# Layer-0 tensor-engine schedule: placement of the second-half transposes of each pair's first batch, and finer waits in the third-weight products

A Trainium2 kernel in raw Bass, reviewed for correctness before it was run.

## The reference

~~~python
import numpy as np
import jax
import jax.numpy as jnp
def _softmax(x, axis=-1):
    return jax.nn.softmax(x, axis=axis)
def _gelu(x):
    return jax.nn.gelu(x, approximate=True)
def _silu(x):
    return jax.nn.silu(x)
def _sigmoid(x):
    return jax.nn.sigmoid(x)
def _layernorm(x, axis=-1, eps=1e-05):
    m = jnp.mean(x, axis=axis, keepdims=True)
    v = jnp.var(x, axis=axis, keepdims=True)
    return (x - m) / jnp.sqrt(v + eps)
def _scatter_add(tgt, idx, src, axis=0):
    return tgt.at[idx].add(src)
def _segment_sum(src, seg, n):
    return jax.ops.segment_sum(src, seg, n)
kernel_name = 'mk_adj_resnorm_d2_adj_r2_282e44'
def setup_inputs(seed: int=0):
    np.random.seed(seed)
    _w = jnp.asarray
    def _rec_inputs():
        import jax
        import jax.numpy as jnp
        _gk = jax.random.key(seed)
        x = -0.0002928 + 1 * jax.random.normal(jax.random.fold_in(_gk, 1), (8, 1024, 128), jnp.float32)
        _a = jax.random.bernoulli(jax.random.fold_in(_gk, 2), 0.00390625, (1024, 1024))
        _a = jnp.logical_or(_a, jnp.swapaxes(_a, -1, -2))
        _a = jnp.logical_or(_a, jnp.eye(1024, dtype=bool))
        _af = _a.astype(jnp.float32)
        _af = _af * jax.random.uniform(jax.random.fold_in(_gk, 3), (1024, 1024), jnp.float32, 0.05, 1)
        adj = _af
        return (x, adj)
    x, adj = _rec_inputs()
    def _L0_gnn_setup():
        import jax, jax.numpy as jnp
        import numpy as np
        N = 2048
        NFEAT, NHID, NCLASS = (128, 256, 128)
        B = 4
        def _slconv(x, adj, S, W):
            support = jnp.einsum('bnf,fh->bnh', x, W)
            weighting = adj * S
            return jnp.einsum('nm,bmh->bnh', weighting, support)
        key = jax.random.key(seed)
        ks = jax.random.split(key, 6)
        x = jax.random.normal(ks[0], (B, N, NFEAT), dtype=jnp.float32)
        adj = jax.random.uniform(ks[1], (N, N), dtype=jnp.float32)
        S = jnp.ones((N, N), dtype=jnp.float32)
        W1 = jax.random.normal(ks[2], (NFEAT, NHID), dtype=jnp.float32) / np.sqrt(NFEAT)
        W2 = jax.random.normal(ks[3], (NHID, 2 * NHID), dtype=jnp.float32) / np.sqrt(NHID)
        W3 = jax.random.normal(ks[4], (2 * NHID, NCLASS), dtype=jnp.float32) / np.sqrt(2 * NHID)
        return {'x': x, 'adj': adj, 'S': S, 'W1': W1, 'W2': W2, 'W3': W3}
    _L0_gnn_all = _L0_gnn_setup()
    _L0_gnn_in = {k: v for k, v in _L0_gnn_all.items() if k in ('W1', 'W2', 'W3')}
    del _L0_gnn_all
    def _L1_gnn_setup():
        import jax, jax.numpy as jnp
        import numpy as np
        B, T, D, H = (64, 1024, 128, 128)
        MAX_SKIP = 4
        def _lstm_last(Wih, Whh, bih, bhh, xs):
            N, _, Hd = xs.shape
            bias = bih + bhh
            def step(carry, x_t):
                h, c = carry
                g = x_t @ Wih.T + h @ Whh.T + bias
                i, f, gg, o = jnp.split(g, 4, axis=-1)
                c = jax.nn.sigmoid(f) * c + jax.nn.sigmoid(i) * jnp.tanh(gg)
                h = jax.nn.sigmoid(o) * jnp.tanh(c)
                return ((h, c), None)
            init = (jnp.zeros((N, Hd), xs.dtype), jnp.zeros((N, Hd), xs.dtype))
            (h_last, _), _ = jax.lax.scan(step, init, jnp.swapaxes(xs, 0, 1))
            return h_last
        key = jax.random.key(seed)
        ks = jax.random.split(key, 8)
        s = 0.05
        x = jax.random.normal(ks[0], (B, T, D), jnp.float32)
        adj = jax.random.uniform(ks[1], (T, T), jnp.float32) / T
        Wg0 = jax.random.normal(ks[2], (D, H), jnp.float32) * s
        bg0 = jnp.zeros((H,), jnp.float32)
        Wg1 = jax.random.normal(ks[3], (H, H), jnp.float32) * s
        bg1 = jnp.zeros((H,), jnp.float32)
        Wih = jax.random.normal(ks[4], (MAX_SKIP, 4 * H, H), jnp.float32) * s
        Whh = jax.random.normal(ks[5], (MAX_SKIP, 4 * H, H), jnp.float32) * s
        bih = jax.random.normal(ks[6], (MAX_SKIP, 4 * H), jnp.float32) * s
        bhh = jax.random.normal(ks[7], (MAX_SKIP, 4 * H), jnp.float32) * s
        return dict(x=x, adj=adj, Wg0=Wg0, bg0=bg0, Wg1=Wg1, bg1=bg1, Wih=Wih, Whh=Whh, bih=bih, bhh=bhh)
    _L1_gnn_all = _L1_gnn_setup()
    _L1_gnn_in = {k: v for k, v in _L1_gnn_all.items() if k in ('Wg0', 'bg0', 'Wg1', 'bg1', 'Wih', 'Whh', 'bih', 'bhh')}
    del _L1_gnn_all
    return {'x': x, 'adj': adj, 'L0_gnn_W1': _L0_gnn_in['W1'], 'L0_gnn_W2': _L0_gnn_in['W2'], 'L0_gnn_W3': _L0_gnn_in['W3'], 'L1_gnn_Wg0': _L1_gnn_in['Wg0'], 'L1_gnn_bg0': _L1_gnn_in['bg0'], 'L1_gnn_Wg1': _L1_gnn_in['Wg1'], 'L1_gnn_bg1': _L1_gnn_in['bg1'], 'L1_gnn_Wih': _L1_gnn_in['Wih'], 'L1_gnn_Whh': _L1_gnn_in['Whh'], 'L1_gnn_bih': _L1_gnn_in['bih'], 'L1_gnn_bhh': _L1_gnn_in['bhh']}
def reference(x, adj, L0_gnn_W1, L0_gnn_W2, L0_gnn_W3, L1_gnn_Wg0, L1_gnn_bg0, L1_gnn_Wg1, L1_gnn_bg1, L1_gnn_Wih, L1_gnn_Whh, L1_gnn_bih, L1_gnn_bhh):
    import jax
    import jax.numpy as jnp
    def _L0_gnn_ref(x, adj, S, W1, W2, W3):
        import jax, jax.numpy as jnp
        import numpy as np
        N = 2048
        NFEAT, NHID, NCLASS = (128, 256, 128)
        B = 4
        def _slconv(x, adj, S, W):
            support = jnp.einsum('bnf,fh->bnh', x, W)
            weighting = adj * S
            return jnp.einsum('nm,bmh->bnh', weighting, support)
        h = jax.nn.relu(_slconv(x, adj, S, W1))
        h = jax.nn.relu(_slconv(h, adj, S, W2))
        return _slconv(h, adj, S, W3)
    def _L1_gnn_ref(x, adj, Wg0, bg0, Wg1, bg1, Wih, Whh, bih, bhh):
        import jax, jax.numpy as jnp
        import numpy as np
        B, T, D, H = (64, 1024, 128, 128)
        MAX_SKIP = 4
        def _lstm_last(Wih, Whh, bih, bhh, xs):
            N, _, Hd = xs.shape
            bias = bih + bhh
            def step(carry, x_t):
                h, c = carry
                g = x_t @ Wih.T + h @ Whh.T + bias
                i, f, gg, o = jnp.split(g, 4, axis=-1)
                c = jax.nn.sigmoid(f) * c + jax.nn.sigmoid(i) * jnp.tanh(gg)
                h = jax.nn.sigmoid(o) * jnp.tanh(c)
                return ((h, c), None)
            init = (jnp.zeros((N, Hd), xs.dtype), jnp.zeros((N, Hd), xs.dtype))
            (h_last, _), _ = jax.lax.scan(step, init, jnp.swapaxes(xs, 0, 1))
            return h_last
        h = jax.nn.relu(jnp.einsum('ts,bsh->bth', adj, x @ Wg0 + bg0))
        h = jax.nn.relu(jnp.einsum('ts,bsh->bth', adj, h @ Wg1 + bg1))
        Bv, Tv, Hd = h.shape
        for p in range(1, MAX_SKIP + 1):
            nw = Tv // p
            wins = h[:, :nw * p, :].reshape(Bv * nw, p, Hd)
            last = _lstm_last(Wih[p - 1], Whh[p - 1], bih[p - 1], bhh[p - 1], wins)
            idx = jnp.arange(nw) * p + (p - 1)
            h = h.at[:, idx, :].set(last.reshape(Bv, nw, Hd))
        return h
    x = _layernorm(x + _L0_gnn_ref(x, adj, adj, L0_gnn_W1, L0_gnn_W2, L0_gnn_W3), axis=-1)
    x = _layernorm(x + _L1_gnn_ref(x, adj, L1_gnn_Wg0, L1_gnn_bg0, L1_gnn_Wg1, L1_gnn_bg1, L1_gnn_Wih, L1_gnn_Whh, L1_gnn_bih, L1_gnn_bhh), axis=-1)
    return x
_drawn_inputs = setup_inputs
def setup_inputs(seed=0):
    import zlib
    import numpy as np
    out = dict(_drawn_inputs(seed))
    spreads = {'L1_gnn_bg0': (0.0, 0.1), 'L1_gnn_bg1': (0.0, 0.487)}
    factors = {'L1_gnn_Whh': 8.0, 'L1_gnn_bih': 3.003, 'L1_gnn_bhh': 3.059}
    for name, (base, spread) in spreads.items():
        noise = np.random.default_rng([zlib.crc32(name.encode()), seed]).standard_normal(out[name].shape)
        drawn = base * np.exp(spread * noise) if base else spread * noise
        out[name] = jnp.asarray(drawn.astype(out[name].dtype))
    for name, factor in factors.items():
        out[name] = (out[name] * factor).astype(out[name].dtype)
    return out
~~~

## The kernel before

This version passed the check below.

Parts that the change does not touch are left out, as marked.

~~~python
from collections import namedtuple
from contextlib import ExitStack
import numpy as np
import concourse.bass as bass
import concourse.mybir as mybir
F32 = mybir.dt.float32
F32R = mybir.dt.float32r
I32 = mybir.dt.int32
ALU = mybir.AluOpType
ACT = mybir.ActivationFunctionType
P = 128
BANK = 512
BANKS = 8
HI, LO = 0, 1
EPS = 1e-5
NEWTON = 3
LN_STEPS = 2 + 3 + 3 * NEWTON
SKIPS = 4
GI, GF, GG, GO = range(4)
def build(nc, x, adj_t, w1, w2, w3, wg0, bg0, wg1, bg1, wih_t, whh_t, bih, bhh, out):
    B, N, F = x.shape
    H1, H2 = w1.shape[1], w2.shape[1]
    MT = N // P
    HALVES = N // BANK
    K2, K3 = H1 // P, H2 // P
    PAIRS = B // 2
    G4 = SKIPS * P
    assert F == P and HALVES == 2 and w3.shape[1] == F and wih_t.shape == (SKIPS, F, 4 * F)
    ctx = ExitStack()
    with ctx:
# ... lines 31 to 39 left out
        KB = 1024
# ... lines 41 to 47 left out
        h1 = sb("h1", [P, 2, MT, H1], F32R, big_at + 8 * KB)
        h2 = sb("h2", [P, 2, K3, N], F32R, big_at)
        adj_raw = sb("adj_raw", [P, MT, N], F32, big_at)
        lw = sb("lw", [P, 2, 2 * SKIPS - 1, G4], F32R, big_at)
        rowsum = sb("rowsum", [P, N], F32R, big_at + 28 * KB)
        r2_at = place(16 * KB)
        y2 = sb("y2", [P, 2, K2, N], F32R, r2_at)
        s3t = sb("s3t", [P, N], F32, r2_at)
        w0_raw = sb("w0_raw", [P, H1 + K2 * H2 + K3 * F], F32, r2_at)
        tile_sum = sb("tile_sum", [P, N], F32, r2_at + 4 * N)
        z = sb("z", [P, 2, N], F32R, r2_at)
        hs_at = r2_at + 8 * KB
        HTW = N + 2
        h0 = sb("h0", [P, 2, N], F32R, hs_at)
        r3_at = place(16 * KB)
        s3 = sb("s3", [P, 2, MT, 2, F], F32R, r3_at)
        w0_at = place(4 * 2 * (H1 + K2 * H2 + K3 * F))
        w1s = sb("w1s", [P, 2, H1], F32R, w0_at)
        w2s = sb("w2s", [P, 2, K2, H2], F32R, w0_at + 8 * H1)
        w3s = sb("w3s", [P, K3, 2, F], F32R, w0_at + 8 * (H1 + K2 * H2))
        lw_raw_at = place(4 * (2 * SKIPS - 1) * G4 + 64)
        lw_raw = sb("lw_raw", [P, 2 * SKIPS - 1, G4], F32, lw_raw_at)
# ... lines 70 to 83 left out
        brow = sb("brow", [P, 2, F], F32R)
        ident_f = sb("ident_f", [P, P], F32)
        ident = sb("ident", [P, P], F32R)
        ones = sb("ones", [P, P], F32R)
# ... lines 88 to 95 left out
        ps = ctx.enter_context(nc.psum_tensor("ps", [P, BANKS, BANK], F32))
        def sem(name):
            return ctx.enter_context(nc.semaphore(name))
# ... lines 99 to 111 left out
        adj_used = sem("adj_used")
        a_mm, a_hi, a_lo = sem("a_mm"), sem("a_hi"), sem("a_lo")
        a_ln = sem("a_ln")
        b_mm, b_hi, b_lo = sem("b_mm"), sem("b_hi"), sem("b_lo")
# ... lines 116 to 131 left out
        out_done = sem("out_done")
        A1, P1, A2, P2, P3, A3 = HALVES, MT * H1 // BANK, HALVES * K2, HALVES * K3, 2 * HALVES, MT // 2
        A_MM = A1 + P1 + A2 + P2 + P3
        A_LO = A_MM + 1
        A_MM_PAIR, A_LO_PAIR = 2 * A_MM + A3, 2 * A_LO + A3
        A_HI = A_LO - HALVES
        A_HI_PAIR = 2 * A_HI
        A_PRE = 1 + MT + 2
        W1_AT = 5
        H2_UNIT, S3_UNIT, TURNED = 0, 1, 2
        TAIL_UNITS = ([(H2_UNIT, 0, g) for g in range(K3)] + [(H2_UNIT, 1, 0), (H2_UNIT, 1, 1), (S3_UNIT, 0, 0), (H2_UNIT, 1, 2), (H2_UNIT, 1, 3),
                      (TURNED, 0, 0), (S3_UNIT, 1, 0), (TURNED, 1, 0)])
        assert K3 == 4 and len(TAIL_UNITS) == P2 + P3
        def tail_unit(j, *unit):
            return j * A_MM + A1 + P1 + A2 + TAIL_UNITS.index(unit)
        assert A_MM_PAIR % BANKS == 0
        def a_lo_of(q):
            if q < 0:
                return a_lo_of(q + A_MM_PAIR) - A_LO_PAIR
            if q >= 2 * A_MM:
                return 2 * A_LO + (q - 2 * A_MM) + 1
            j, r = divmod(q, A_MM)
            return j * A_LO + r + 1 + (r >= A1 + P1 + A2)
        LW = 2 * SKIPS - 1
        B_PRE = MT
        ADDED = 7
        B_MM = 8
        GB = 6
# ... lines 160 to 164 left out
        X, Y, Z = 0, 1, 2
# ... lines 166 to 174 left out
        SLOT = [step(Y, 1, 0), ("stats", 3), ("adj_x", 0, 0, 8), ("ahead",), step(X, 3, 0),
# ... lines 176 to 181 left out
        DRAIN = [("adj_x", 0, 0, 4), step(Y, 1, 0, held=True), step(X, 3, 0), ("adj_x", 0, 4, 8),
# ... lines 183 to 187 left out
        LAST = [step(Z, 1, 0), step(Y, 3, 1, back=2, held=True), step(Z, 1, 0, BANK),
# ... lines 189 to 196 left out
        SLOTS = B + 1
# ... lines 198 to 231 left out
        CELL_STEPS = (2, 4)
        PER_SLOT = {
# ... lines 234 to 242 left out
        AHEAD = {k: [sum(f(m) for m in range(n)) for n in range(SLOTS + 1)] for k, f in PER_SLOT.items()}
        LOOP0 = 3
        TURNS = (B - 1 - LOOP0) // 2
        PER_TURN = {k: v[LOOP0 + 2] - v[LOOP0] for k, v in AHEAD.items()}
        assert PER_TURN["gate"] % GB == 0
        FIN_PRE = 2
# ... lines 249 to 272 left out
                at = len(steps_of(slot - back))
        def needs(slot, k):
            u = steps_of(slot)[k]
            if u.s > 0:
                return before(slot, k, lambda v, b: b + v.back == u.back
                              and (v.p, v.s, v.w0) == (u.p, u.s - 1, u.w0))
            if u.p == 1:
                return None
            return before(slot, k, lambda v, b: b + v.back == u.back and (v.p, v.s) == (u.p - 1, u.p - 2))
        def span(u, n=None):
            at = u.w0 % BANK
            return slice(at, at + (n or u.n))
        def h_in(slot, back):
            return ht_last if slot - back == B - 1 else ht[:, :, (slot - back) % 2, :]
        def gates_in(stream):
            return gates_last if stream == Z else gates[:, stream]
        def hstep_in(stream):
            return hstep_last if stream == Z else hstep[:, :, stream]
        def place_before(slot, k):
            u = steps_of(slot)[k]
            return before(slot, k, lambda v, b: v.stream == u.stream and span(v).start < span(u).stop
                          and span(u).start < span(v).stop)
        def columns(u, nw):
            first = u.w0 * u.p + u.s
            return slice(first, first + u.p * (nw - 1) + 1, u.p)
        def loop_slot_steps_match():
            for slot in (LOOP0, LOOP0 + 1):
                for k in range(len(steps_of(slot))):
                    assert needs(slot, k) == needs(slot + 2, k)
        loop_slot_steps_match()
        def whh(p):
            return SKIPS + p - 2
        def f32(ap):
            return ap.bitcast(F32)
        block = ctx.enter_context(nc.Block())
        @block.sync
        def _(sp):
            for m in range(MT):
                if m == 1:
                    sp.dma_start(xb[:, 0], x[0].rearrange("(t p) c -> p t c", p=P)).then_inc(x0_in, 16)
                if m == W1_AT:
                    sp.dma_start(w0_raw[:, 0:H1], w1).then_inc(w1_in, 16)
                sp.dma_start(square[:, m, :], adj_t[m * P:(m + 1) * P, :]).then_inc(adj_in[m], 16)
            sp.dma_start(w0_raw[:, H1:H1 + K2 * H2].rearrange("p (k g) -> p k g", k=K2),
                         w2.rearrange("(k p) g -> p k g", p=P)).then_inc(w0_in, 16)
            sp.dma_start(w0_raw[:, H1 + K2 * H2:].rearrange("p (k g) -> p k g", k=K3),
                         w3.rearrange("(k p) g -> p k g", p=P)).then_inc(w0_in, 16)
            for b in range(1, B):
                sp.dma_start(xb[:, b], x[b].rearrange("(t p) c -> p t c", p=P)).then_inc(xr_in, 16)
            for k, small in enumerate((wg0, wg1, bg0, bg1)):
                sp.dma_start(wg_raw[:, k, :], small).then_inc(lw_in, 16)
            sp.dma_start(lb_raw[:, 0, :], bih).then_inc(lw_in, 16)
            sp.dma_start(lb_raw[:, 1, :], bhh).then_inc(lw_in, 16)
            sp.dma_start(lw_raw[:, 0:SKIPS, :], wih_t.rearrange("s f g -> f s g")).then_inc(lw_in, 16)
            sp.dma_start(lw_raw[:, SKIPS:, :], whh_t[1:].rearrange("s f g -> f s g")).then_inc(lw_in, 16)
            sp.wait_ge(a_mm, PAIRS * A_MM_PAIR - A3)
            for m in range(MT):
                sp.dma_start(adj_raw[:, m, :], adj_t[m * P:(m + 1) * P, :]).then_inc(adj_in[m], 16)
            with sp.Fori(0, B - 1) as b:
                sp.wait_ge(out_ready, b + 1)
                sp.dma_start(out[bass.ds(b, 1)].rearrange("b (t p) c -> p (b t) c", p=P),
                             xb[:, bass.ds(b, 1)].rearrange("p b t c -> p (b t) c")
                             ).then_inc(out_done, 16)
            for v, done in ((0, (out_ready, B)), (1, (half_ready, 1))):
                sp.wait_ge(*done)
                sp.dma_start(out[B - 1].rearrange("(t p) c -> p t c", p=P)[:, 4 * v:4 * v + 4, :],
                             xb[:, B - 1, 4 * v:4 * v + 4, :]).then_inc(out_done, 16)
            sp.wait_ge(out_done, 16 * (B + 1))
        @block.gpsimd
        def _(pool):
            nc.gpsimd.memset(ident_f[:], 1.0).then_inc(eye_set, 1)
            pool.wait_ge(eye_set, 1)
            nc.gpsimd.affine_select(out=ident_f[:], in_=ident_f[:], compare_op=ALU.is_equal, fill=0.0,
                                    base=0, pattern=[[-1, P]], channel_multiplier=1).then_inc(eye_set, 1)
        @block.tensor
        def _(pe):
            def product(dst, stat, mov, start, stop):
                pe.matmul(dst, stat(HI), mov(HI), start=start, stop=False)
                pe.matmul(dst, stat(HI), mov(LO), start=False, stop=False)
                return pe.matmul(dst, stat(LO), mov(HI), start=False, stop=stop)
            def adj_by(dst, src, half, m0=0, m1=MT, tile_ready=None):
                for m in range(m0, m1):
                    if tile_ready is not None:
                        tile_ready(m)
                    last = product(dst, lambda i: src(i, m),
                                   lambda i: adj[:, i, m, half * BANK:(half + 1) * BANK], m == 0, m == MT - 1)
                return last
            def pair_products(it, first=False):
                waited = [-A_PRE]
                def lo_reached(n):
                    if n > waited[0]:
                        waited[0] = n
                        pe.wait_ge(a_lo, it * A_LO_PAIR + (A_PRE + n))
                def bank_free(q):
                    lo_reached(a_lo_of(q - BANKS))
                for j in range(2):
                    q = j * A_MM
                    if j == 1:
                        lo_reached(a_lo_of(A1 + P1 + A2 - 1) + 1)
                    elif first:
                        lo_reached(1 - A_PRE)
                    if first and j == 0:
                        for m in range(MT):
                            lo_reached(1 + (m + 1) + (m >= W1_AT) - A_PRE)
                            for half in range(HALVES):
                                last = product(ps[:, half, :], lambda i: node[:, i, m * P:(m + 1) * P],
                                               lambda i: adj[:, i, m, half * BANK:(half + 1) * BANK],
                                               m == 0, m == MT - 1)
                                if m == MT - 1:
                                    last.then_inc(a_mm, 1)
                        q += HALVES
                    else:
                        for half in range(HALVES):
                            bank_free(q)
                            adj_by(ps[:, q % BANKS, :], lambda i, m: node[:, i, m * P:(m + 1) * P],
                                   half).then_inc(a_mm, 1)
                            q += 1
                    lo_reached(0)
                    per = BANK // H1
                    for u in range(P1):
                        bank_free(q)
                        lo_reached(a_lo_of(j * A_MM + u * per * P // BANK))
                        for t in range(per):
                            nt = (u * per + t) * P
                            last = product(ps[:, q % BANKS, t * H1:(t + 1) * H1],
                                           lambda i: y1[:, i, nt:nt + P], lambda i: w1s[:, i, :], True, True)
                        last.then_inc(a_mm, 1)
                        q += 1
                    h1_unit = j * A_MM + A1
                    for half in range(HALVES):
                        for k in range(K2):
                            bank_free(q)
                            def h1_ready(m):
                                lo_reached(a_lo_of(h1_unit + m // per))
                            adj_by(ps[:, q % BANKS, :], lambda i, m: h1[:, i, m, k * P:(k + 1) * P], half,
                                   tile_ready=h1_ready if half == 0 and k == 0 else None).then_inc(a_mm, 1)
                            q += 1
                    y2_unit = h1_unit + P1
                    def turn_half(half):
                        q = tail_unit(j, TURNED, half, 0)
                        bank_free(q)
                        lo_reached(a_lo_of(tail_unit(j, S3_UNIT, half, 0)))
                        for t in range(4):
                            nt = (4 * half + t) * P
                            last = pe.transpose(ps[:, q % BANKS, t * F:(t + 1) * F], s3t[:, nt:nt + P], ident_f[:])
                        last.then_inc(a_mm, 1)
                    for what, half, g in TAIL_UNITS:
                        cols = slice(half * BANK, (half + 1) * BANK)
                        if what == H2_UNIT:
                            bank_free(q)
                            lo_reached(a_lo_of(y2_unit + (half + 1) * K2 - 1))
                            for k in range(K2):
                                last = product(ps[:, q % BANKS, :], lambda i: w2s[:, i, k, g * P:(g + 1) * P],
                                               lambda i: y2[:, i, k, cols], k == 0, k == K2 - 1)
                            last.then_inc(a_mm, 1)
                        elif what == S3_UNIT:
                            bank_free(q)
                            lo_reached(a_lo_of(tail_unit(j, H2_UNIT, half, K3 - 1)))
                            for k in range(K3):
                                last = product(ps[:, q % BANKS, :], lambda i: w3s[:, k, i, :],
                                               lambda i: h2[:, i, k, cols], k == 0, k == K3 - 1)
                            last.then_inc(a_mm, 1)
                        elif (j, half) != (1, 1):
                            turn_half(half)
                        q += 1
                for m in range(MT):
                    if m == 1:
                        turn_half(1)
                    lo_reached(a_lo_of(tail_unit(1, TURNED, m // 4, 0)))
                    for u in range(A3):
                        if m == 0:
                            bank_free(q + u)
                        for t in range(2):
                            nt = (2 * u + t) * P
                            dst = ps[:, (q + u) % BANKS, 2 * t * F:(2 * t + 2) * F]
                            for a, b in ((HI, HI), (HI, LO), (LO, HI)):
                                last = pe.matmul(dst, adj[:, a, m, nt:nt + P],
                                                 s3[:, b, m, :, :].rearrange("p j c -> p (j c)"),
                                                 start=(m == 0 and t == 0 and (a, b) == (HI, HI)),
                                                 stop=(m == MT - 1 and a == LO), skip_group_check=True)
                        if m == MT - 1:
                            last.then_inc(a_mm, 1)
                    if m < MT - 1:
                        last.then_inc(adj_used, 1)
            pe.wait_ge(eye_set, 2)
            pair_products(0, first=True)
            with pe.Fori(1, PAIRS) as it:
                pair_products(it)
            def bias_product(dst, stat, mov, start):
                return pe.matmul(dst, stat, mov, start=start, stop=True)
            def pe_slot(slot, turn):
                waited = [-1]
                def lo_reached(n):
                    if n > waited[0]:
                        waited[0] = n
                        pe.wait_ge(b_lo, ahead("lo", slot, turn, B_PRE + n))
                def bank_free(r):
                    if r >= 2:
                        lo_reached(b_lo_of(slot, r - 2))
                    elif slot == 0 and r == 1:
                        pe.wait_ge(a_lo, A_PRE + PAIRS * A_LO_PAIR)
                    elif slot >= 2:
                        pe.wait_ge(fin_add, ahead("fin", slot, turn, FIN_PRE + r - 1))
                def mm_unit(r):
                    return ps[:, GB + r % 2, :]
                if slot == 0:
                    pe.wait_ge(a_lo, A_PRE + PAIRS * A_LO_PAIR - 1)
                if 0 < slot < B:
                    lo_reached(0)
                k, gate, n_fin, begun = 0, 0, 0, False
                for item in items(slot):
                    if isinstance(item, Step) or item[0] == "ahead":
                        u = steps_of(slot)[k]
                        if slot == 1 and k == 0:
                            pe.wait_ge(lw_lo, LW)
                        if u.p == 1:
                            lo_reached(0)
                        cols = columns(u, u.n)
                        src = h0 if u.p == 1 else h_in(slot, u.back)
                        names = gates_of(u.s)
                        reads = needs(slot, k)
                        def gate_bank(a):
                            return ps[:, (AHEAD["gate"][slot] + gate + a) % GB, 0:u.n]
                        def gate_bank_free(a):
                            n = gate + a + 1 - GB
                            if AHEAD["gate"][slot] + n > 0:
                                pe.wait_ge(gate_act, ahead("gate", slot, turn, n))
                        def h_ready():
                            pe.wait_ge(h_done, ahead("unit", slot, turn, k - reads + 1))
                        if u.s == 0 and u.p > 1:
                            h_ready()
                        for a, g in () if begun else enumerate(names):
                            if a in (0, 2):
                                gate_bank_free(min(a + 1, len(names) - 1))
                            last = product(gate_bank(a), lambda i: lw[:, i, u.p - 1, g * F:(g + 1) * F],
                                           lambda i: src[:, i, cols], True, u.s == 0)
                            if u.s == 0:
                                last.then_inc(gate_mm, 1)
                        begun = item[0] == "ahead"
                        if begun:
                            continue
                        if u.s > 0:
                            h_ready()
                            for a, g in enumerate(names):
                                product(gate_bank(a), lambda i: lw[:, i, whh(u.p), g * F:(g + 1) * F],
                                        lambda i: hstep_in(u.stream)[:, i, span(u)], False,
                                        True).then_inc(gate_mm, 1)
                        k, gate = k + 1, gate + len(names)
                    elif item[0] == "adj_x":
                        _, half, m0, m1 = item
                        if m0 == 0:
                            bank_free(half)
                        def tile_split(m):
                            pe.wait_ge(b_lo, m + 1)
                        last = adj_by(mm_unit(half), lambda i, m: node[:, i, m * P:(m + 1) * P], half, m0, m1,
                                      tile_split if slot == 0 and half == 0 else None)
                        if m1 == MT:
                            last.then_inc(b_mm, 1)
                    elif item[0] == "wg0":
                        v = item[1]
                        bank_free(2 + v)
                        lo_reached(b_lo_of(slot, v))
                        for t in range(4):
                            nt = (4 * v + t) * P
                            dst = mm_unit(2 + v)[:, t * F:(t + 1) * F]
                            last = product(dst, lambda i: z[:, i, nt:nt + P], lambda i: wgs[:, i, 0, :],
                                           True, True)
                        last.then_inc(b_mm, 1)
                    elif item[0] == "rowsum":
                        pe.wait_ge(acc_lo, 1)
                        pe.wait_ge(const_set, 1)
                        for half in range(HALVES):
                            cols = slice(half * BANK, (half + 1) * BANK)
                            parts = [adj[:, i, m, cols] for m in range(ADDED, MT) for i in (HI, LO)]
                            parts += [h0[:, HI, cols], h0[:, LO, cols]]
                            for n, part in enumerate(parts):
                                last = pe.matmul(ps[:, half, :], ones[:], part, start=(n == 0),
                                                 stop=(n == len(parts) - 1))
                        last.then_inc(sum_mm, 1)
                    elif item[0] == "bias":
                        pe.wait_ge(sum_lo, 1)
                        for t in range(MT):
                            last = bias_product(ps[:, t // 4, t % 4 * F:(t % 4 + 1) * F],
                                                rowsum[:, t * P:(t + 1) * P], brow[:, 0, :], True)
                        last.then_inc(bias_mm, 1)
                    elif item[0] == "adj_h":
                        _, half, m0, m1 = item
                        if m0 == 0:
                            bank_free(4 + half)
                        def h_tile_ready(m):
                            lo_reached(b_lo_of(slot, 2 + m // 4))
                        last = adj_by(mm_unit(4 + half), lambda i, m: node[:, i, m * P:(m + 1) * P], half,
                                      m0, m1, h_tile_ready)
                        if m1 == MT:
                            last.then_inc(b_mm, 1)
                    elif item[0] == "wg1":
                        half = item[1]
                        bank_free(6 + half)
                        lo_reached(b_lo_of(slot, 4 + half))
                        cols = slice(half * BANK, (half + 1) * BANK)
                        product(mm_unit(half), lambda i: wgs[:, i, 1, :], lambda i: z[:, i, cols],
                                True, False)
                        bias_product(mm_unit(half), brow[:, 1, :], rowsum[:, cols], False).then_inc(b_mm, 1)
                    elif item[0] == "fin":
                        _, v, back = item
                        if v == 0:
                            last_step = before(slot, k, lambda w, b: b + w.back == back and w.p == SKIPS
                                               and w.s == SKIPS - 1)
                            pe.wait_ge(h_done, ahead("unit", slot, turn, k - last_step + 1))
                        if slot < B:
                            lo_reached(b_lo_of(slot, 6 + v))
                        else:
                            lo_reached(0)
                            pe.wait_ge(fin_add, ahead("fin", slot, turn, FIN_PRE + n_fin - 1))
                        for t in range(4):
                            nt = (4 * v + t) * P
                            dst = mm_unit(v)[:, t * F:(t + 1) * F]
                            pe.matmul(dst, h_in(slot, back)[:, HI, nt:nt + P], ident[:], start=True, stop=False)
                            last = pe.matmul(dst, h_in(slot, back)[:, LO, nt:nt + P], ident[:],
                                             start=False, stop=True)
                        last.then_inc(fin_mm, 1)
                        n_fin += 1
            slots(pe, pe_slot)
        @block.scalar
        def _(act):
# ... lines 598 to 616 left out
            nc.scalar.activation(w2s[:, HI, :, :].rearrange("p k g -> p (k g)"), w0_raw[:, H1:H1 + K2 * H2],
                                 ACT.Copy)
            nc.scalar.activation(w3s[:, :, HI, :], w0_raw[:, H1 + K2 * H2:].rearrange("p (k g) -> p k g", k=K3),
                                 ACT.Copy).then_inc(a_hi, 1)
            with act.Fori(0, PAIRS) as it:
                for j in range(2):
                    mm0 = it * A_MM_PAIR + j * A_MM
                    q = 0
                    def hi_part(dst, func):
                        act.wait_ge(a_mm, mm0 + (q + 1))
                        nc.scalar.activation(dst, ps[:, (j * A_MM + q) % BANKS, :], func).then_inc(a_hi, 1)
                    for half in range(HALVES):
                        hi_part(y1[:, HI, half * BANK:(half + 1) * BANK], ACT.Copy)
# ... lines 630 to 639 left out
                    for what, half, g in TAIL_UNITS:
                        cols = slice(half * BANK, (half + 1) * BANK)
                        if what == H2_UNIT:
                            hi_part(h2[:, HI, g, cols], ACT.Relu)
                        elif what == TURNED:
                            act.wait_ge(a_mm, mm0 + (q + 1))
                            nc.scalar.activation(
                                s3[:, HI, 4 * half:4 * half + 4, j, :], ps[:, (j * A_MM + q) % BANKS, :].rearrange(
                                    "p (t c) -> p t c", t=4), ACT.Copy).then_inc(a_hi, 1)
                        q += 1
            for m in range(MT):
# ... lines 651 to 653 left out
                else:
                    act.wait_ge(a_mm, PAIRS * A_MM_PAIR)
                nc.scalar.activation(adj[:, HI, m, :], adj_raw[:, m, :], ACT.Copy).then_inc(b_hi, 1)
            act.wait_ge(acc_step, ADDED - 1)
            nc.scalar.activation(h0[:, HI, :], tile_sum[:], ACT.Copy).then_inc(acc_hi, 1)
            def act_slot(slot, turn):
                def hi_part(r, dst, func):
                    act.wait_ge(b_mm, ahead("mm", slot, turn, r + 1))
                    nc.scalar.activation(dst, ps[:, GB + r % 2, :], func).then_inc(b_hi, 1)
                k, gate, begun, n_ended = 0, 0, [], 0
                for item in items(slot):
                    if isinstance(item, Step):
# ... lines 666 to 670 left out
                        for g in gates_of(u.s):
                            act.wait_ge(gate_mm, ahead("gate", slot, turn, gate + 1))
                            col = (u.p - 1) * 4 + g
                            nc.scalar.activation(gates_in(u.stream)[:, g, at],
                                                 ps[:, (AHEAD["gate"][slot] + gate) % GB, 0:u.n],
                                                 ACT.Tanh if g == GG else ACT.Sigmoid,
                                                 bias=lb[:, col:col + 1]).then_inc(gate_act, 1)
# ... lines 678 to 693 left out
                    elif item[0] == "rowsum":
                        act.wait_ge(sum_mm, 1)
                        nc.scalar.activation(h0[:, HI, :], ps[:, 0:2, :].rearrange("p a c -> p (a c)"),
                                             ACT.Copy).then_inc(sum_hi, 1)
                    elif item[0] == "bias":
                        act.wait_ge(bias_mm, 1)
                        for v in range(2):
                            nc.scalar.activation(bias0[v][:], ps[:, v, :], ACT.Copy).then_inc(bias_set, 1)
                    elif item[0] == "wg0":
                        act.wait_ge(bias_add, ahead("bias", slot, turn, item[1] + 1))
                        nc.scalar.activation(node[:, HI, cols], ps[:, GB + item[1], :], ACT.Relu).then_inc(b_hi, 1)
                    elif item[0] == "adj_h" and item[3] == MT:
                        hi_part(4 + item[1], z[:, HI, cols], ACT.Copy)
# ... lines 707 to 717 left out
        def _(dve):
# ... lines 719 to 783 left out
            nc.vector.tensor_tensor(w2s[:, LO, :, :].rearrange("p k g -> p (k g)"), w0_raw[:, H1:H1 + K2 * H2],
                                    f32(w2s[:, HI, :, :]).rearrange("p k g -> p (k g)"), ALU.subtract)
            lo_part(w3s[:, :, LO, :], w0_raw[:, H1 + K2 * H2:].rearrange("p (k g) -> p k g", k=K3),
                    w3s[:, :, HI, :], a_lo)
            def pair(it, first=False):
# ... lines 789 to 791 left out
                for j in range(2):
# ... lines 793 to 795 left out
                    def bank():
                        return ps[:, (j * A_MM + q) % BANKS, :]
                    def hi_ready():
                        dve.wait_ge(a_hi, hi0 + (n_hi + 1))
# ... lines 800 to 822 left out
                    for what, half, g in TAIL_UNITS:
                        cols = slice(half * BANK, (half + 1) * BANK)
                        if what == H2_UNIT:
                            hi_ready()
                            lo_relu(h2[:, LO, g, cols], bank(), h2[:, HI, g, cols], a_lo)
                        elif what == S3_UNIT:
                            dve.wait_ge(a_mm, it * A_MM_PAIR + (j * A_MM + q + 1))
                            nc.vector.tensor_copy(s3t[:, cols], bank()).then_inc(a_lo, 1)
                            n_hi -= 1
                        else:
# ... lines 833 to 837 left out
            def pair_sums(it):
                for u in range(A3):
                    q = 2 * A_MM + u
                    dve.wait_ge(a_mm, it * A_MM_PAIR + (q + 1))
                    rows = xb[:, pick(it * 2, 2), 2 * u:2 * u + 2, :]
                    nc.vector.tensor_tensor(rows, rows, ps[:, q % BANKS, :].rearrange(
                        "p (t j c) -> p j t c", t=2, j=2), ALU.add).then_inc(a_lo, 1)
            def pair_rows(it):
# ... lines 846 to 870 left out
            dve.wait_ge(eye_set, 2)
            nc.vector.tensor_copy(ident[:], ident_f[:]).then_inc(own, 1)
            dve.wait_ge(own, 4)
            nc.vector.memset(f32(ones[:]), 1.0).then_inc(const_set, 1)
# ... lines 875 to 893 left out
            def dve_slot(slot, turn):
# ... lines 895 to 901 left out
                for item in items(slot):
# ... lines 903 to 945 left out
                    if item[0] == "adj_x" and item[3] == MT:
                        hi_ready(item[1] + 1)
                        lo_part(z[:, LO, cols], ps[:, GB + item[1], :], z[:, HI, cols], b_lo)
                    elif item[0] == "rowsum":
                        dve.wait_ge(sum_hi, 1)
                        nc.vector.tensor_tensor(h0[:, LO, :], ps[:, 0:2, :].rearrange("p a c -> p (a c)"),
                                                f32(h0[:, HI, :]), ALU.subtract)
                        nc.vector.tensor_scalar(rowsum[:], f32(h0[:, HI, :]), sel[:, 0:1], None,
# ... lines 954 to 958 left out
                    elif item[0] == "wg0":
                        if slot == 0:
                            dve.wait_ge(bias_set, 1 + item[1])
                        dve.wait_ge(b_mm, ahead("mm", slot, turn, 2 + item[1] + 1))
                        unit = ps[:, GB + item[1], :]
                        nc.vector.tensor_tensor(unit, unit, bias0[item[1]][:], ALU.add).then_inc(bias_add, 1)
                        hi_ready(2 + item[1] + 1)
                        lo_relu(node[:, LO, cols], ps[:, GB + item[1], :], node[:, HI, cols], b_lo)
                    elif item[0] == "adj_h" and item[3] == MT:
                        hi_ready(4 + item[1] + 1)
                        lo_part(z[:, LO, cols], ps[:, GB + item[1], :], z[:, HI, cols], b_lo)
                    elif item[0] == "split":
                        hi_ready(7)
                        x_lo(batch_of(slot, turn, -1), b_lo)
                    elif item[0] == "wg1":
                        hi_ready(7 + splits(slot) + item[1])
                        lo_relu(h0[:, LO, cols], ps[:, GB + item[1], :], h0[:, HI, cols], b_lo)
                    elif item[0] == "fin":
                        _, v, back = item
                        dve.wait_ge(fin_mm, ahead("fin", slot, turn, n_fin + 1))
                        rows = xb[:, pick(batch_of(slot, turn, back), 1), 4 * v:4 * v + 4, :].rearrange(
                            "p b t c -> p (b t c)")
                        nc.vector.tensor_tensor(rows, rows, ps[:, GB + v, :], ALU.add).then_inc(fin_add, 1)
                        n_fin += 1
                    elif item[0] in ("stats", "root", "scale", "part"):
# ... lines 984 to 1007 left out
def kernel(x, adj, L0_gnn_W1, L0_gnn_W2, L0_gnn_W3, L1_gnn_Wg0, L1_gnn_bg0, L1_gnn_Wg1, L1_gnn_bg1,
# ... lines 1009 to 1024 left out
    for name, a in host.items():
        a = np.ascontiguousarray(a)
        arrays[f"in_{name}"] = a
        args.append(nc.dram_tensor(f"in_{name}", a.shape, mybir.dt.from_np(a.dtype), kind="ExternalInput").ap())
    out = nc.dram_tensor("out_0", tuple(np.shape(x)), F32, kind="ExternalOutput").ap()
# ... lines 1030 to 1033 left out
~~~

## The change

The transposes that turn `s3t` back to node-major layout must wait for the vector engine to copy the last third-weight product out of PSUM, which leaves the tensor engine idle between the two batches of a pair. The change makes `turn_half` take `j` and issues batch 0's second half after the first adjacency product of batch 1, so that the copy is hidden behind 24 matmuls. Batch 1's second half stays behind the first step of the paired adjacency product. The third-weight products now wait for each `h2` block separately and so can start before the last block is split.

~~~diff
--- before.py
+++ after.py
@@ -364,8 +364,16 @@
                         waited[0] = n
                         pe.wait_ge(a_lo, it * A_LO_PAIR + (A_PRE + n))
                 def bank_free(q):
                     lo_reached(a_lo_of(q - BANKS))
+                def turn_half(j, half):
+                    q = tail_unit(j, TURNED, half, 0)
+                    bank_free(q)
+                    lo_reached(a_lo_of(tail_unit(j, S3_UNIT, half, 0)))
+                    for t in range(4):
+                        nt = (4 * half + t) * P
+                        last = pe.transpose(ps[:, q % BANKS, t * F:(t + 1) * F], s3t[:, nt:nt + P], ident_f[:])
+                    last.then_inc(a_mm, 1)
                 for j in range(2):
                     q = j * A_MM
                     if j == 1:
                         lo_reached(a_lo_of(A1 + P1 + A2 - 1) + 1)
@@ -385,8 +393,10 @@
                         for half in range(HALVES):
                             bank_free(q)
                             adj_by(ps[:, q % BANKS, :], lambda i, m: node[:, i, m * P:(m + 1) * P],
                                    half).then_inc(a_mm, 1)
+                            if (j, half) == (1, 0):
+                                turn_half(0, 1)
                             q += 1
                     lo_reached(0)
                     per = BANK // H1
                     for u in range(P1):
@@ -407,16 +417,8 @@
                             adj_by(ps[:, q % BANKS, :], lambda i, m: h1[:, i, m, k * P:(k + 1) * P], half,
                                    tile_ready=h1_ready if half == 0 and k == 0 else None).then_inc(a_mm, 1)
                             q += 1
                     y2_unit = h1_unit + P1
-                    def turn_half(half):
-                        q = tail_unit(j, TURNED, half, 0)
-                        bank_free(q)
-                        lo_reached(a_lo_of(tail_unit(j, S3_UNIT, half, 0)))
-                        for t in range(4):
-                            nt = (4 * half + t) * P
-                            last = pe.transpose(ps[:, q % BANKS, t * F:(t + 1) * F], s3t[:, nt:nt + P], ident_f[:])
-                        last.then_inc(a_mm, 1)
                     for what, half, g in TAIL_UNITS:
                         cols = slice(half * BANK, (half + 1) * BANK)
                         if what == H2_UNIT:
                             bank_free(q)
@@ -426,19 +428,19 @@
                                                lambda i: y2[:, i, k, cols], k == 0, k == K2 - 1)
                             last.then_inc(a_mm, 1)
                         elif what == S3_UNIT:
                             bank_free(q)
-                            lo_reached(a_lo_of(tail_unit(j, H2_UNIT, half, K3 - 1)))
                             for k in range(K3):
+                                lo_reached(a_lo_of(tail_unit(j, H2_UNIT, half, k)))
                                 last = product(ps[:, q % BANKS, :], lambda i: w3s[:, k, i, :],
                                                lambda i: h2[:, i, k, cols], k == 0, k == K3 - 1)
                             last.then_inc(a_mm, 1)
-                        elif (j, half) != (1, 1):
-                            turn_half(half)
+                        elif half == 0:
+                            turn_half(j, half)
                         q += 1
                 for m in range(MT):
                     if m == 1:
-                        turn_half(1)
+                        turn_half(1, 1)
                     lo_reached(a_lo_of(tail_unit(1, TURNED, m // 4, 0)))
                     for u in range(A3):
                         if m == 0:
                             bank_free(q + u)
~~~

## The check

The check is the build for the chip, then a run in the instruction-level simulator with its race detector on. The run must end, and the outputs must be finite and agree with the reference within bounds. The ways it can end:

A. it passes
B. a data race: two accesses to the same memory (SBUF, PSUM or DRAM) that nothing orders, a PSUM bank conflict among them
C. a semaphore race: a wait that different increments can meet, or an increment or clear that is not ordered with a wait and can change what the wait sees
D. deadlock or hang: instructions wait on each other for ever, whether the build finds the cycle, the simulator stops, or the run times out
E. NaN or inf turns up in an output or on the way
F. wrong values: finite, but they differ from the reference by more than the check allows
G. a read of memory that was never written or still holds another tile's data, or an access out of bounds
H. the build refuses the kernel: no space, an operand or instruction that the hardware rules do not allow, or a check of the builder such as low-precision accumulation
I. the chip stops the program with an error

## The review, before the run

Constants: MT=8, A1=2, P1=4, A2=4, P2=8, P3=4, A3=4. So A_MM=22, A_LO=23, A_MM_PAIR=48 and A_LO_PAIR=50. The tail starts at unit 10. For j=0, S3 half 0 is unit 16, TURNED 0 is 19, S3 half 1 is 20 and TURNED 1 is 21. Batch 1's first adjacency unit is 22.

**Finer waits in S3: safe.** For j=0, half 0, `lo_reached(a_lo_of(tail_unit(j, H2_UNIT, half, k)))` gives 12, 13, 14, 15. These rise, and each covers the `h2` block that step reads. The LO split follows the HI write through `hi_ready()`. A wait inside an accumulation group is harmless.

**Deadlock: none found.**
- Batch 1 opens with a wait for a_lo_of(9)+1 = 11, and `bank_free(22)` needs a_lo_of(14) = 16.
- The moved `turn_half(0, 1)` needs a_lo_of(13) = 15 and a_lo_of(20) = 22.
- Value 22 is the DVE copy of S3 half 1, which waits for a_mm 21. Units 0 to 20 supply that before unit 22 starts.
- The total of a_mm per pair is still 48.

**`s3t` lifetime: safe.** It shares `r2_at` with `y2`. The next writer there is batch 1's A2 output, whose products follow the moved transposes in PE order.

**Bank reuse: safe on the PE side.** Unit 21 uses bank 5, last held by unit 13. Unit 29 takes bank 5 next and waits for a_lo_of(21) = 23, DVE's split of TURNED 1.

**Batch 1's half 1: safe.** `turn_half(1, 1)` still comes at m == 1. The A3 units increment `a_mm` only at m == MT-1, so unit 43 keeps its rank.

**Order of `a_mm` increments: the least trusted place.** `a_mm` is one running count, and consumers use the unit number as the rank of its increment. ACT's TURNED branch says `act.wait_ge(a_mm, mm0 + (q + 1))`. For j=0, half 1, q = 21, so it waits for mm0+22. The diff leaves this line alone.

PE now issues:
1. Unit 20, which brings the count to 21.
2. Unit 22, through `adj_by(...).then_inc(a_mm, 1)`, which brings it to 22.
3. Unit 21, the four transposes into bank 5, which bring it to 23.

ACT's wait for 22 is therefore met by the adjacency product in bank 6. ACT then reads bank 5 for `s3[:, HI, 4:8, 0, :]` before the transposes have signalled.

Nothing else orders the two. The transposes wait only for `a_lo` 22, the DVE copy of S3 half 1, which does not depend on this ACT read. ACT waits for nothing later than unit 22.

In time they nearly coincide. ACT has long been parked on that wait, and PE goes straight from unit 22 to the transposes. It is a PE write against an ACT read of the same bank and partitions, which the Trainium skill's PSUM page describes as a collision error, not something the hardware arbitrates.

Unit 22's own consumer waits for 23. That count now means unit 21 is done, which implies unit 22 is done, so that reader is safe. Of these two ACT reads, only the TURNED read is early. The pattern repeats in every pair, in the first call and in the `Fori`.

If nothing flagged the overlap, ACT could take HI from unit 13's old H2 block. DVE's LO could be taken against different bank contents, and `s3` could be wrong. The stale bank is initialised, so neither NaN nor an unwritten read is expected. With the race detector on, the unordered bank 5 accesses should be reported first. All increments of `a_mm` come from PE in program order, so this is not a semaphore race.

Incrementing for unit 21 before unit 22, or renumbering the waits of ACT and DVE to the new issue order, would restore the match.

Chances: A 4%, B 86%, C 2%, D 2%, E 0.5%, F 4%, G 0.5%, H 0.5%, I 0.5%.

Forecast: B

## The result

The version failed with a data race.

~~~text
PsumBankConflict: PSUM bank conflict (core 0): Activation READ(ps) and the earlier PE WRITE(ps) both use PSUM bank 5, partitions 0-31, and nothing orders them: the earlier instruction is PE instruction #272 and engine Activation is only synchronized with PE instructions through #268. Two engines may not access one 2048-byte PSUM bank within the same 32-partition quadrant at the same time, reads included and whether or not their bytes overlap (here partitions 0-127 on PE and 0-127 on Activation): the bank is one single-ported RAM per partition and the hardware does not arbitrate. On trn2 the NEFF runs to completion and NRT reports TRAINIUM_NC_ERROR_TYPE_PSUM_COLLISION (NRT_EXEC_COMPLETED_WITH_ERR, code 1004), a colliding read can return corrupted data and a colliding Activation or DVE write is mostly dropped; measured for every pairing of a PE write, an Activation read or write and a DVE read or write in one block, clean across quadrants and across banks. Order the two with a semaphore wait, or put them on different banks. (neuron-cc's scheduler fences such pairs, in a pass concourse does not run; Tile serializes the accesses to each PSUM bank.)
Prior Instruction I-462 :  PE Matmult out=[dt.float32@ps_set+2944:[[4096, 128], [1, 128]]] in=[dt.float32@ident_f_82_set:[[128, 128], [1, 128]], dt.float32@s3t_60_set+896:[[1024, 128], [1, 128]]] start_tensor_calc=True stop_tensor_calc=True is_transpose=True tile_size=(128, 128) tile_position=(0, 0)  update:S[a_mm]++1
Current Instruction I-4311 : ACT Activation wait:S[a_mm]>=R[Activation_tmp_4308] out=[dt.float32r@s3_65_set+1024:[[4096, 128], [256, 4], [1, 128]]] in=[dt.float32@ps_set+2560:[[4096, 128], [1, 512]], 0, 1, 0] func=ActivationFunctionType.Copy  update:S[a_hi]++1
~~~

## The repair

A later version passed the same check. Against the failing version:

~~~diff
--- before.py
+++ after.py
@@ -386,22 +386,26 @@
                                 last = product(ps[:, half, :], lambda i: node[:, i, m * P:(m + 1) * P],
                                                lambda i: adj[:, i, m, half * BANK:(half + 1) * BANK],
                                                m == 0, m == MT - 1)
                                 if m == MT - 1:
                                     last.then_inc(a_mm, 1)
                         q += HALVES
                     else:
                         for half in range(HALVES):
                             bank_free(q)
-                            adj_by(ps[:, q % BANKS, :], lambda i, m: node[:, i, m * P:(m + 1) * P],
-                                   half).then_inc(a_mm, 1)
+                            def x_tile(i, m):
+                                return node[:, i, m * P:(m + 1) * P]
+                            m0 = 0
                             if (j, half) == (1, 0):
+                                m0 = MT // 2
+                                adj_by(ps[:, q % BANKS, :], x_tile, half, 0, m0)
                                 turn_half(0, 1)
+                            adj_by(ps[:, q % BANKS, :], x_tile, half, m0).then_inc(a_mm, 1)
                             q += 1
                     lo_reached(0)
                     per = BANK // H1
                     for u in range(P1):
                         bank_free(q)
                         lo_reached(a_lo_of(j * A_MM + u * per * P // BANK))
                         for t in range(per):
                             nt = (u * per + t) * P
                             last = product(ps[:, q % BANKS, t * H1:(t + 1) * H1],
~~~

## Why

**The fault.** `a_mm` is one running count. Its consumers use a unit's number, plus one, as the value to wait for. That holds only while the tensor engine increments in unit order. The change broke the order at one place in each pair:

- `if (j, half) == (1, 0):` / `turn_half(0, 1)` now stands after `adj_by(...)` with `.then_inc(a_mm, 1)`.
- `turn_half(0, 1)` is unit `tail_unit(0, TURNED, 1, 0)` = 2 + 4 + 4 + 11 = 21.
- The adjacency product in front of it is batch 1's first unit, q = A_MM = 22.

Units 0 to 20 bring the count to 21. Unit 22 then brings it to 22, and the last transpose of unit 21 brings it to 23.

The scalar engine was not changed. For `(TURNED, 1, 0)` of batch 0 it runs `act.wait_ge(a_mm, mm0 + (q + 1))` with q = 21, so it waits for `mm0` + 22. Unit 22, in bank 6, meets that wait. The engine then reads `ps[:, (j * A_MM + q) % BANKS, :]`, which is bank 5, while the transposes into bank 5 have no order against it.

**The message agrees in detail.**
- The PE write goes to `ps_set+2944`, which is 5 × 512 + 384: bank 5, t = 3. It reads `s3t_60_set+896`, which is nt = 7 × 128, so half 1.
- The reader writes `s3_65_set+1024`, which is tile 4 of HI with j = 0.
- PE matmuls and transposes issued in the first pair through unit 22, counted from 1: 48 (A1) + 24 (P1) + 96 (A2) + 48 (H2) + 24 (S3) + 4 (first turned half) + 24 (unit 22) = 268. The scalar engine is "only synchronized with PE instructions through #268". The four transposes are then 269 to 272, and the message names #272. This places the conflict in `pair_products(0, first=True)`.

**The repair.** For `(j, half) == (1, 0)` it sets `m0 = MT // 2` and issues `adj_by(ps[:, q % BANKS, :], x_tile, half, 0, m0)` without an increment. It then issues `turn_half(0, 1)`, and last the remaining tiles with `.then_inc(a_mm, 1)`. The last transpose now makes the 22nd increment and unit 22 the 23rd, so number and rank agree again. The scalar engine's wait for 22 is now met by the write that it reads.

This is a cure, not a silencing: the wait value is unchanged and its meaning is restored. The vector engine's copy that the transposes wait for still has matmuls to hide behind, 12 of them in place of 24.

Splitting the product keeps one accumulation group, because `adj_by` starts at m == 0 and stops at m == MT - 1. The transposes in between go to bank 5, not bank 6.

`x_tile` only names the old lambda. The finer `h2` waits in the third-weight products, and `turn_half` taking `j`, are kept unchanged in the later version, which passed; they have no part in the fault.

**Not settled.** The run stopped at the first conflict, so the values that the unordered read would have given are not shown. The vector engine's lines for the turned half are left out, so whether it would also have touched bank 5 early is not shown.

## On a chip

Yes: the scalar engine and the tensor engine can be in bank 5 on the same partitions at once, which the Trainium skill's PSUM page says the hardware reports as a collision with status 1004 and corrupted reads, without arbitrating. Even where the accesses miss each other in time, the code's wait lets the read take bank 5 before the transposes, so `s3` could hold values taken from an older unit's data. No chip run is shown.

## The review in hindsight

The review was right in both letter and cause. The deciding step was to treat `a_mm` as a rank and not just as a total. It checked that "The total of a_mm per pair is still 48" and did not stop there, but wrote out the new issue order 20, 22, 21 with the count after each. It set that against the scalar engine's line that the diff does not touch, `act.wait_ge(a_mm, mm0 + (q + 1))`, and got a wait for 22 met by the product in bank 6.

It then looked for any other edge between the transposes and the read, and found none. The message names the same bank, the same engines and the same kinds of access, a PE write and an Activation read. Of its two proposed repairs, the first, incrementing for unit 21 before unit 22, is the order that the passing version restores.

## What to carry to other kernels

When a counting semaphore stands for a sequence of units, moving one unit past another changes what some of the wait values mean, even if the totals still match. After any reordering on the producing engine, list the increments in their new order and compare each with the consumers' wait values, including consumers that the diff does not touch. If a unit with a lower number must be slipped into the middle of another, hold back the other unit's increment until the slipped work has signalled, as the repair here does, and check that no wait of the slipped work depends on the increment held back.
